# A change to a kernel

A Trainium2 kernel in raw Bass. Each change is traced through the code before it is run; then its result is given, and at the end why.

## The inputs

From the reference program:

~~~python
kernel_name = 'mk_adj_resnorm_d2_adj_r2_eb8da8'
~~~

The reference program's inputs, by name, type and shape:

~~~text
x: float32 [5120, 64]
adj: float32 [5120, 5120]
L0_gnn_W_u: float32 [64, 64]
L0_gnn_diag_u: float32 [2048]
L0_gnn_par_u: float32 [2]
L0_gnn_W_i: float32 [64, 64]
L0_gnn_diag_i: float32 [3072]
L0_gnn_par_i: float32 [2]
L0_gnn_ln_gamma: float32 [64]
L0_gnn_ln_beta: float32 [64]
L1_gnn_weight: float32 [4, 64, 64]
L1_gnn_bias: float32 [64]
~~~

## The kernel

This version passes the check below. Parts that the changes do not touch are left out, as marked.

~~~python
from contextlib import ExitStack
import concourse.bass as bass
from concourse import mybir
F32 = mybir.dt.float32
BF16 = mybir.dt.bfloat16
ALU = mybir.AluOpType
ACT = mybir.ActivationFunctionType
AX = mybir.AxisListType.X
P = 128
H = 64
PH = 2 * H
Q32 = 32
BANK = 512
PW = 256
# ... lines 15 to 26 stand in the diff
    N = adj.shape[0]
    NU = diag_u.shape[0]
    NB = N // P
    NG = N // BANK
    NJ = N // PW
    GB = BANK // P
    NS = NG // 2
    SB = 2 * GB
    UB = NU // P
    assert x.shape[1] == H and N % (2 * BANK) == 0 and NU % P == 0 and NG % 2 == 0 and NJ % 2 == 0
    assert (2 * NG) % TURNED == 0 and UB % 2 == 0
    with ExitStack() as ctx:
        def sb(name, shape, dt=F32):
            return ctx.enter_context(nc.sbuf_tensor(name, shape, dt))
        def sem(name):
            return ctx.enter_context(nc.semaphore(name))
        panel_size = NB * PW
        shared = sb("shared", [P, 2 * panel_size + NB * H + PB * SB * P])
        panels = [shared[:, k * panel_size:(k + 1) * panel_size].rearrange("p (b c) -> p b c", c=PW)
                  for k in range(2)]
        at = 2 * panel_size
        e = shared[:, at:at + NB * H].rearrange("p (b f) -> p b f", f=H)
        at += NB * H
        low_turned = shared[:, at:at + PB * SB * P].rearrange("p (cc b r) -> p b cc r", cc=PB, r=P)
        sums1 = shared[:, 0:N]
        sums2 = shared[:, N:2 * N]
        norm_squares = [shared[:, N + n * BANK:N + (n + 1) * BANK] for n in range(NS)]
        norm_terms = [shared[:, N + (NS + n) * BANK:N + (NS + n + 1) * BANK] for n in range(NS)]
        at = 2 * N
        r_start = shared[:, at:at + NB * H].rearrange("p (k f) -> p k f", f=H)
        at += NB * H
        p_turned = shared[0:H, at:at + BANK]
        at += BANK
        o_turned = shared[:, at:at + BANK]
        at += BANK
        terms = sb("terms", [P, NB, 3 * H])
        xq = sb("xq", [P, NB, H])
        tile_size = GB * BANK
        raw_base = sb("raw", [P, 2 * SPAN * tile_size])
        turned_base = sb("turned", [P, TURNED * tile_size])
        raw = [raw_base[:, k * tile_size:(k + 1) * tile_size] for k in range(RAW)]
        turned = [turned_base[:, k * tile_size:(k + 1) * tile_size] for k in range(TURNED)]
# ... lines 69 to 78 stand in the diff
        centres = sb("centres", [P, PH])
        both = sb("both", [P, H])
        zeros = sb("zeros", [P, BANK], BF16)
        t_sum = sb("t_sum", [P, PW])
        t_cols = sb("t_cols", [P, 2, PB * H])
        t_quart = sb("t_quart", [P, GB * H])
        scratch = sb("scratch", [P, 4, BANK])
        at_turned = [scratch[:, 2 + k, :] for k in range(AT)]
        squares = sb("squares", [P, BANK])
# ... lines 88 to 91 left out
        diag_rows = sb("diag_rows", [NB, P])
        diag = sb("diag", [P, NB])
# ... lines 94 to 98 left out
        rows = sb("rows", [P, 3, H])
        bias_column = sb("bias_column", [P, 1])
        banks = [ctx.enter_context(nc.psum_tensor(f"bank{i}", [P, BANK], F32)) for i in range(8)]
        h_bank = banks[0:NS]
# ... lines 103 to 113 left out
        xq_made = sem("xq_made")
        late_loaded = sem("late_loaded")
        zeroed = sem("zeroed")
        ident_made = sem("ident_made")
# ... lines 118 to 123 left out
        seg_loaded = [[sem(f"seg_loaded{k}_{s}") for s in range(NS)] for k in range(2)]
        seg_done = sem("seg_done")
        at_made = sem("at_made")
        at_copied = sem("at_copied")
        at_used = sem("at_used")
# ... lines 129 to 134 stand in the diff
        t_copied = sem("t_copied")
        t_combined = sem("t_combined")
        t_ready = sem("t_ready")
        t_quartered = sem("t_quartered")
# ... lines 139 to 143 left out
        pool_step = sem("pool_step")
# ... lines 145 to 147 left out
        raw_loaded = [sem(f"raw_loaded{k}") for k in range(RAW)]
        pair_loaded = [sem(f"pair_loaded{k}") for k in range(SLOTS)]
# ... lines 150 to 166 left out
        o_copied = sem("o_copied")
        out_summed = sem("out_summed")
        out_taken = sem("out_taken")
        out_made = sem("out_made")
# ... lines 171 to 180 stand in the diff
        FINISH = 4
        END3 = [sum(g + 1 for g in ROWS3[:i + 1]) for i in range(NG)]
        PAIR = 2 * NG
        first_rows = [(g, DOWN[k + i]) for k in range(0, NG, 2) for g in range(2) for i in range(2)]
        T2 = T1 + NG * NG
        late_tiles = sweep2 + sweep3
        row_end = {n: T1 + ((n + 1) * NG if n else PAIR - 2) for n in range(NG)}
# ... lines 188 to 192 left out
        def late_place(n):
            place = n % (TURNED + MORE_TURNED)
            if n >= TURNED + MORE_TURNED:
                return place, T2 + n - TURNED - MORE_TURNED
            return place, T2 - TURNED + place if place < TURNED else None
        all_tiles = first_rows + [(g, c) for g in range(2, NG) for c in DOWN] + late_tiles
        loads = []
        load_of = []
        for n, (g, c) in enumerate(all_tiles):
            if loads and loads[-1][0:2] == (g, c // SPAN):
                loads[-1] = (g, c // SPAN, n)
            else:
# ... lines 205 to 211 stand in the diff
            at_column = (window * NQ + q) * SPAN * P
            queue.dma_start(pairs[u % SLOTS][Q32 * q:Q32 * (q + 1), :].rearrange("p (b n) -> p b n", b=GB * NQ),
                            rows_of[:, :, at_column:at_column + SPAN * P]).then_inc(pair_loaded[u % SLOTS], DMA)
        def by_chunk(a, width):
            return a.rearrange("p (k f) -> p k f", f=width)
        def wide(a, count):
            return a.rearrange("p (k o) -> p k o", o=1).to_broadcast([P, count, H])
        def quarter(a, g, q):
            return a.rearrange("(w q c g j) f -> w g q j c f", q=NQ, c=GB, g=SPAN, j=Q32)[g // SPAN][g % SPAN][q]
        def chunk_order(a):
            return a.rearrange("p (q c j) -> p c q j", q=NQ, j=Q32)
        def split(a):
            return a.rearrange("p (c q j) -> p c q j", q=NQ, j=Q32)
        block = ctx.enter_context(nc.Block())
        @block.sync
        def _(sp):
            sp.dma_start(diag_rows[0:UB, :], diag_u.rearrange("(b p) -> b p", p=P)).then_inc(consts_loaded, DMA)
            sp.dma_start(diag_rows[UB:NB, :], diag_i.rearrange("(b p) -> b p", p=P)).then_inc(consts_loaded, DMA)
            sp.dma_start(e[:, :, :], x.rearrange("(b p) f -> p b f", p=P)).then_inc(x_loaded, DMA)
            sp.wait_ge(w_cleared, 1)
            for k, a in enumerate((W_u, W_i)):
                for half in range(2):
                    rows_of = slice(H * half, H * (half + 1))
                    sp.dma_start(w_pair[rows_of, k, rows_of], a).then_inc(consts_loaded, DMA)
            for k, a in enumerate((par_u, par_i)):
                sp.dma_start(par[:, 2 * k:2 * k + 2], a.rearrange("(o n) -> o n", o=1).to_broadcast([P, 2]))\
                    .then_inc(consts_loaded, DMA)
            seg_rows = adj.rearrange("(s b p) c -> s p b c", p=P, b=SB)
            tile_rows = adj.rearrange("(g b i) c -> g i b c", b=BANK // Q32, i=Q32)
            def load_layer0_tile(k, last, column):
                if last is not None:
                    sp.wait_ge(tile_turned, last + 1 + RAW)
                for q in (0, 2, 1, 3):
                    sp.dma_start(raw[k][Q32 * q:Q32 * (q + 1), :].rearrange("p (b c) -> p b c", c=P),
                                 tile_rows[2 * SEGS[k] + 1][:, :, bass.ds(column + P * q, P)])\
                        .then_inc(raw_loaded[k], DMA)
            def load_panel(slot, uses, column, tiles=(), first=False):
                for k, s in enumerate(SEGS):
# ... lines 250 to 274 stand in the diff
                    load_part(sp, u, q)
        @block.gpsimd
        def _(pool):
            nc.gpsimd.memset(ident[:, :], 0.0).then_inc(pool_step, 1)
            nc.gpsimd.memset(both[:, :], 0.0).then_inc(pool_step, 1)
            pool.wait_ge(pool_step, 2)
            nc.gpsimd.affine_select(out=ident[:, :], in_=ident[:, :], compare_op=ALU.not_equal, fill=1.0,
                                    base=0, pattern=[[-1, P]], channel_multiplier=1).then_inc(ident_made, 1)
            nc.gpsimd.affine_select(out=both[:, :], in_=both[:, :], compare_op=ALU.not_equal, fill=1.0,
                                    base=0, pattern=[[-1, H]], channel_multiplier=1).then_inc(pool_step, 1)
            pool.wait_ge(pool_step, 3)
# ... lines 286 to 291 stand in the diff
                    .then_inc(late_loaded, DMA)
# ... lines 293 to 309 stand in the diff
            for n, g in enumerate(ROWS3):
                pool.wait_ge(out_made, n + 1)
                for q in range(NQ):
                    pool.dma_start(quarter(out, g, q), by_chunk(scratch[Q32 * q:Q32 * (q + 1), 2 + n % 2, 0:GB * H], H))\
                        .then_inc(out_stored[n % 2], DMA)
            for k in range(2):
                pool.wait_ge(out_stored[k], DMA * NQ * (NG // 2))
        @block.vector
        def _(dve):
# ... lines 319 to 324 left out
            def remove_mean(a, count):
                mean = stats[:, 0, 0:count]
                chain(nc.vector.tensor_reduce(out=mean, in_=a, axis=AX, op=ALU.add))
                chain(nc.vector.tensor_scalar(mean, mean, 1.0 / H, None, ALU.mult))
                chain(nc.vector.tensor_tensor(a, a, wide(mean, count), ALU.subtract))
            def variance(squares_of, count):
                var = stats[:, 0, 0:count]
                chain(nc.vector.tensor_reduce(out=var, in_=squares_of, axis=AX, op=ALU.add))
                nc.vector.tensor_scalar(var, var, 1.0 / H, EPS, ALU.mult, ALU.add).then_inc(var_made, 1)
# ... lines 334 to 339 left out
            dve.sem_inc(tile_turned, RAW)
            nc.vector.memset(w_pair[:, :, :], 0.0).then_inc(w_cleared, 1)
            dve.wait_ge(consts_loaded, DMA * 8)
# ... lines 343 to 347 left out
            chain(nc.vector.tensor_copy(diag[:, :], t_bank[:, 0:NB]))
            dve.wait_ge(x_loaded, DMA)
            for s in SEGS:
                b = slice(s * SB, (s + 1) * SB)
                nc.vector.tensor_tensor(xq[:, b, :], e[:, b, :], wide(diag[:, b], SB), ALU.mult).then_inc(x_scaled, 1)
            for n, s in enumerate(SEGS):
                b = slice(s * SB, (s + 1) * SB)
                dve.wait_ge(e_product, n + 1)
                nc.vector.tensor_tensor(e[:, b, :], by_chunk(banks[n % 2][:, :], H), e[:, b, :], ALU.add)\
                    .then_inc(e_made, 1)
            def turn_pair_tile(n, place, last):
                u = load_of[n]
                dve.wait_ge(pair_loaded[u % SLOTS], DMA * NQ * (u // SLOTS + 1))
                if last is not None:
                    dve.wait_ge(tile_used, last + 1 + TURNED)
                part_of = pairs[u % SLOTS].rearrange("p (b c g i) -> p g b c i", c=GB, g=SPAN, i=Q32)
                nc.vector.transpose(turned[place].rearrange("p (c b i) -> p b c i", c=GB, i=Q32),
                                    part_of[:, all_tiles[n][1] % SPAN]).then_inc(tile_turned, 1)
            def turn_tile(slot, loads, place, last):
# ... lines 367 to 373 stand in the diff
                if 0 in quadrants:
                    dve.wait_ge(low_used, j)
                low = panels[slot][:, SEGS[-1] * SB:(SEGS[-1] + 1) * SB, :].rearrange("p b (cc c) -> p b cc c", c=P)
                for q in quadrants:
                    for c in range(NQ):
                        last = nc.vector.transpose(
                            low_turned[Q32 * c:Q32 * (c + 1), :, :, Q32 * q:Q32 * (q + 1)],
                            low[Q32 * q:Q32 * (q + 1), :, :, Q32 * c:Q32 * (c + 1)])
                if NQ - 1 in quadrants:
                    last.then_inc(low_made, 1)
            def turn_across(slot, j):
                dve.wait_ge(spread_made, j)
# ... lines 386 to 391 stand in the diff
                        last = nc.vector.tensor_copy(t_quart[Q32 * q:Q32 * (q + 1), c * H:(c + 1) * H],
                                                     t_cols[Q32 * c:Q32 * (c + 1), q // PB, q % PB * H:(q % PB + 1) * H])
                last.then_inc(t_quartered, 1)
# ... lines 395 to 401 stand in the diff
                dve.wait_ge(xq_step, g * 3 + 2)
                nc.vector.tensor_tensor(part, part, wide(mean, GB), ALU.subtract).then_inc(xq_step, 1)
                dve.wait_ge(xq_step, g * 3 + 3)
            def beside_panel(slot, j, m):
# ... lines 406 to 418 stand in the diff
                beside()
# ... lines 420 to 427 stand in the diff
            dve.wait_ge(ident_made, 2)
            centre, centre_gamma = by_chunk(centres[:, 0:H], H), by_chunk(centres[:, H:PH], H)
            chain(nc.vector.tensor_copy(centres[:, 0:H], both[:, :]))
            remove_mean(centre, 1)
            chain(nc.vector.tensor_tensor(centre_gamma, centre, rows[:, 0:1, :], ALU.mult))
            remove_mean(centre_gamma, 1)
            chain(nc.vector.tensor_tensor(w[:, 0, :], w[:, 0, :], both[:, :], ALU.add))
            remove_mean(w[:, :, :], 4)
            remove_mean(rows[:, 2:3, :], 1)
            chain(nc.vector.memset(bias_column[:, :], 0.0))
            chain(nc.vector.tensor_tensor(squares[0:H, 0:H], rows[0:H, 2, :], both[0:H, :], ALU.mult))
            chain(nc.vector.tensor_reduce(out=bias_column[0:H, :], in_=squares[0:H, 0:H], axis=AX, op=ALU.add))
# ... lines 440 to 445 left out
            nc.vector.tensor_scalar(w_sums3[:, :], w[:, 3, :], 2.0, None, ALU.mult).then_inc(weights_made, 1)
            with dve.Fori(NG - 1 - NG // 2, NG - 1) as m:
                def center_two():
# ... lines 449 to 455 stand in the diff
            quarter_t(NG - 1)
            turn_low(1, NJ, range(NQ - 1))
            def norm_step(n, step):
                y, sq = by_chunk(norm_terms[n], H), by_chunk(squares[:, :], H)
                k = slice(2 * SEGS[n] * GB, 2 * (SEGS[n] + 1) * GB)
# ... lines 461 to 463 left out
                elif step == 1:
                    chain(nc.vector.tensor_tensor(y, y, inverse_root(2 * GB), ALU.mult))
                elif step == 2:
                    chain(nc.vector.tensor_tensor(y, y, xq[:, k, :], ALU.add))
                    chain(nc.vector.tensor_tensor(sq, y, y, ALU.mult))
                elif step == 3:
                    variance(sq, 2 * GB)
                else:
                    if n == 1:
                        dve.wait_ge(tile_used, TURNED + T1)
                        dve.wait_ge(spread_used, NJ + 1)
                    nc.vector.tensor_tensor(terms[:, k, 0:H], y, inverse_root(2 * GB), ALU.mult).then_inc(normed, 1)
            def sweep1_tile(n, g, c):
                if g == c and g >= 2:
                    dve.wait_ge(diag_used, g - 1)
                turn_pair_tile(n, place1(g, c, n), T1 + n - TURNED)
# ... lines 480 to 520 left out
            def late_tile(n):
                place, last = late_place(n)
                if last is None and place >= TURNED:
                    dve.wait_ge(diag_used, NG - TURNED + 1 + place - TURNED)
                turn_pair_tile(NG * NG + n, place, last)
            def finish(n):
                y, sq = by_chunk(scratch[:, 2 + n % 2, 0:GB * H], H), by_chunk(squares[:, 0:GB * H], H)
                if n >= 2:
                    dve.wait_ge(out_stored[n % 2], DMA * NQ * (n // 2))
# ... lines 530 to 532 left out
                nc.vector.tensor_tensor(y, halves[:, :, H:PH], y, ALU.add).then_inc(out_taken, 1)
# ... lines 534 to 556 left out
        @block.scalar
        def _(act):
            for n in range(NS):
# ... lines 560 to 562 left out
                nc.scalar.copy(scratch[:, n % 2, :], turn_bank[n % 2][:, :]).then_inc(x_copied, 1)
            act.sem_inc(at_copied, 2)
            act.sem_inc(spread_made, 1)
            def copy_turned(i, before):
# ... lines 567 to 581 stand in the diff
                nc.scalar.copy(t_sum[:, :], t_bank[:, 0:PW]).then_inc(t_copied, 1)
                act.wait_ge(t_combined, j + 1)
                nc.scalar.copy(t_cols[:, slot, :], t_bank[:, PW:PW + PB * H]).then_inc(t_ready, 1)
# ... lines 585 to 591 stand in the diff
            nc.scalar.activation(stats[:, 1, 0:1], ident[:, 0:1], ACT.Sqrt)
            layer0_panel(1, 1)
            with act.Fori(1, NJ // 2) as two:
                layer0_panel(0, two * 2)
                layer0_panel(1, two * 2 + 1)
            def take_h(n, s):
# ... lines 598 to 603 stand in the diff
                    act.wait_ge(low_used, NJ + 1)
                rows_of = h_bank[s][:, :].rearrange("p (q c g i) -> p g c q i", q=2, c=GB, g=SPAN)
                for g in range(SPAN):
                    last = nc.scalar.copy(scratch[:, n % 2, g * PW:(g + 1) * PW]
                                          .rearrange("p (c q i) -> p c q i", c=GB, q=2), rows_of[:, g])
                last.then_inc(h_copied, 1)
            def take_y(n, s):
                act.wait_ge(h_turned, n + 1)
                for g, bank in enumerate((h_bank[s], t_bank)):
                    part = slice(g * PW, (g + 1) * PW)
                    nc.scalar.activation(by_chunk(norm_squares[n][:, part], H), by_chunk(bank[:, :], PH)[:, :, 0:H],
                                         ACT.Square)
                    last = nc.scalar.copy(by_chunk(norm_terms[n][:, part], H), by_chunk(bank[:, :], PH)[:, :, H:PH])
                last.then_inc(y_copied, 1)
            def root(n, count):
                act.wait_ge(var_made, n + 1)
                nc.scalar.activation(stats[:, 1, 0:count], stats[:, 0, 0:count], ACT.Sqrt).then_inc(root_made, 1)
# ... lines 621 to 631 stand in the diff
                    load_part(act, u, q)
                issued[0] += 1
            def load_through(used):
# ... lines 635 to 664 stand in the diff
            take_y(NS - 1, SEGS[-1])
            for n in range(4, 2 * NS):
                load_through(n // 2 * 5 + n % 2 * 3 - 9)
                root(n, 2 * GB)
            def take_row(n, parity, kept):
                load_through(row_end[n] - T1)
                act.wait_ge(tile_used, TURNED + row_end[n])
                nc.scalar.copy(split(scratch[:, parity, :]), chunk_order(sum_bank[parity][:, :])).then_inc(row_copied, 1)
                if kept is not None:
                    act.wait_ge(row_copied, n + 1)
                    nc.scalar.copy(kept, scratch[:, parity, :]).then_inc(row_kept, 1)
            def take_q(g, parity):
                load_through(row_end[g] - T1)
# ... lines 678 to 681 left out
                nc.scalar.copy(sums1[0:H, g * BANK:(g + 1) * BANK], scratch[0:H, parity, :]).then_inc(row_kept, 1)
            def take_u(g, parity):
# ... lines 684 to 687 left out
                nc.scalar.copy(sums1[H:P, g * BANK:(g + 1) * BANK], scratch[H:P, parity, :]).then_inc(row_kept, 1)
# ... lines 689 to 691 left out
            for row in range(2, NG):
# ... lines 693 to 695 left out
                act.wait_ge(tile_used, row * (NG - 1) + (TURNED + T1 + NG))
# ... lines 697 to 699 left out
            for i, g in enumerate(DOWN[1:]):
                take_row(ROWS1 + i, i % 2, sums2[:, g * BANK:(g + 1) * BANK])
# ... lines 702 to 708 left out
            for i in range(NG):
# ... lines 710 to 716 left out
                for j in done:
                    load_through(START3 + END3[j] + FINISH)
                    root(2 * NS + j, GB)
                take_row(ROWS2 + i, (ROWS2 + i) % 2, None)
            take_output(NG - 1)
            root(2 * NS + NG - 1, GB)
        @block.tensor
        def _(pe):
# ... lines 725 to 730 stand in the diff
            pe.wait_ge(consts_loaded, DMA * 8)
            nc.tensor.transpose(t_bank[:, 0:NB], diag_rows[:, :], ident[0:NB, 0:NB]).then_inc(diag_turned, 1)
            def turn_x(n, s):
# ... lines 734 to 736 left out
                for c in range(SB // 2):
                    b = s * SB + 2 * c
                    last = nc.tensor.transpose(turn_bank[n % 2][:, c * P:(c + 1) * P],
                                               xq[:, b:b + 2, :].rearrange("p k f -> p (k f)"), ident[:, :])
                last.then_inc(x_turned, 1)
            def multiply_x(n, s):
# ... lines 743 to 745 left out
                for c in range(SB // 2):
                    items = int(s * SB + 2 * c >= UB)
# ... lines 748 to 750 left out
            turn_x(0, SEGS[0])
            for n, s in enumerate(SEGS):
                if n + 1 < NS:
                    turn_x(n + 1, SEGS[n + 1])
# ... lines 755 to 767 left out
            UNITS = [(k, cc) for k in range(NS) for cc in range(PB)]
            def turn_blocks(slot, k, cc, before):
                i = k * PB + cc
                pe.wait_ge(at_copied, before + (i + 1))
# ... lines 772 to 774 left out
                last.then_inc(at_made, 1)
            def add_h(slot, k, cc, before, stop):
                i = k * PB + cc
                pe.wait_ge(at_copied, before + (i + 3))
                nc.tensor.matmul(h_bank[SEGS[k]][0:H, :], t_cols[:, slot, cc * H:(cc + 1) * H], at_turned[i % AT],
                                 start=False, stop=stop, skip_group_check=True).then_inc(at_used, 1)
            def add_h_low(slot, cc, j, stop):
                if cc == 0:
                    pe.wait_ge(low_made, j)
                for gg in range(2):
                    last = nc.tensor.matmul(h_bank[SEGS[-1]][H * gg:H * (gg + 1), :],
                                            t_cols[:, slot, cc * H:(cc + 1) * H],
                                            low_turned[:, gg * GB:(gg + 1) * GB, cc, :],
                                            start=False, stop=stop, skip_group_check=True)
                if cc == PB - 1:
                    last.then_inc(low_used, 1)
            def add_h_spread(slot, cc, j, stop):
                if cc == 0:
                    pe.wait_ge(spread_made, j + 1)
                for gg in range(2):
                    last = nc.tensor.matmul(h_bank[SEGS[ACROSS]][H * gg:H * (gg + 1), :],
                                            t_cols[:, slot, cc * H:(cc + 1) * H],
                                            spread[:, cc, gg * GB:(gg + 1) * GB, :],
# ... lines 798 to 808 stand in the diff
            def combine_t(j):
                pe.wait_ge(t_copied, j + 1)
                for cc in range(PB):
                    last = nc.tensor.matmul(t_bank[:, PW + cc * H:PW + (cc + 1) * H], t_sum[:, cc * P:(cc + 1) * P],
                                            both[:, :], start=True, stop=True)
# ... lines 814 to 832 stand in the diff
                    if u == 0:
                        pe.wait_ge(t_ready, j)
                    if cc == 0:
                        pe.wait_ge(seg_loaded[slot][SEGS[k]], loads)
# ... lines 837 to 846 stand in the diff
                last = add_t(0, k, 0, 1)
            last.then_inc(t_summed, 1)
            pe.wait_ge(zeroed, 1)
            for s in SEGS:
                nc.tensor.matmul(h_bank[s][:, :], zeros[:, 0:P], zeros[:, :], start=True, stop=False,
                                 skip_group_check=True)
            combine_t(0)
            layer0_panel(1, 1, DMA)
            with pe.Fori(0, NJ // 2 - 1) as two:
                layer0_panel(0, two * 2 + 2, (two + 2) * DMA, two)
                layer0_panel(1, two * 2 + 3, (two + 2) * DMA, two)
            def turn_h(n, s):
# ... lines 859 to 861 left out
                for g, bank in enumerate((h_bank[s], t_bank)):
                    for c in range(GB):
                        for half in (slice(0, H), slice(H, P)):
                            last = nc.tensor.matmul(bank[half, c * P:(c + 1) * P],
                                                    scratch[half, n % 2, (g * GB + c) * H:(g * GB + c + 1) * H],
                                                    centres[half, :], start=True, stop=True)
                last.then_inc(h_turned, 1)
            pe.wait_ge(weights_made, 6)
            pe.wait_ge(t_ready, NJ)
            before = (NJ - 1) * ITEMS
            for u in range(len(UNITS) + 1):
                if u < ITEMS:
                    turn_blocks(1, *UNITS[u], before)
# ... lines 875 to 881 stand in the diff
                else:
                    add_h(1, k, cc, before, cc == PB - 1)
                    if u == 1:
                        pe.wait_ge(t_quartered, NG)
                    for c in range(cc * GB // PB, (cc + 1) * GB // PB):
                        add_h_tile(k, c, T1 - TILED + k, c == GB - 1)
                if cc == 0 and k >= 1:
                    turn_h(k - 1, SEGS[k - 1])
            def add_tile(t, place, c, parity, first, last_tile, columns, middle=None):
                pe.wait_ge(tile_turned, t + 1 + RAW)
                for i in range(GB):
                    if i == GB // 2 and middle:
                        middle()
                    last = nc.tensor.matmul(sum_bank[parity][:, :], terms[:, c * GB + i, columns],
                                            turned[place][:, i * BANK:(i + 1) * BANK],
                                            start=(first and i == 0), stop=(last_tile and i == GB - 1),
                                            skip_group_check=True)
                last.then_inc(tile_used, 1)
            def add_tile_halves(t, place, c, parity, first, last_tile, middle=None):
                pe.wait_ge(tile_turned, t + 1 + RAW)
# ... lines 902 to 928 left out
            def add_tile_p(t, place, c, parity, first, middle=None, diag=None):
                pe.wait_ge(tile_turned, t + 1 + RAW)
# ... lines 931 to 941 left out
            def fold(row, parity):
                pe.wait_ge(odd_copied, row - 1)
                pe.wait_ge(fold_cleared, 1)
                nc.tensor.matmul(sum_bank[parity][0:H, :], both[:, :], squares[:, :], start=False, stop=False,
                                 skip_group_check=True)
            def sweep1_row(row, parity, tile):
                pe.wait_ge(u_copied, row - 1)
                nc.tensor.matmul(sum_bank[parity][:, :], zeros[:, 0:P], zeros[:, :], start=True, stop=False,
                                 skip_group_check=True)
                for k, c in enumerate(DOWN):
                    place = place1(row, c, k)
# ... lines 953 to 976 left out
            pe.wait_ge(zeroed, 2)
# ... lines 978 to 1008 left out
            def output_sums(i, g):
                at = slice(g * BANK, (g + 1) * BANK)
# ... lines 1011 to 1073 left out
~~~

## The check

Each version is built for the chip and then run in the instruction-level simulator with its race detector on. The run must end, and the outputs must be finite and agree with the reference within bounds. A version can fail by a data race, a semaphore race, a deadlock, NaN or inf, wrong values, a read of memory that it has not written, or a refusal by the build. The simulator fills memory that was never written with NaN and refuses most reads of bytes that still belong to an earlier tile.

## Change 1, to the kernel above

~~~diff
--- before.py
+++ after.py
@@ -15,12 +15,13 @@
 PB = PW // P
 NQ = P // Q32
 EPS = 1e-5
-RAW = 3
+RAW = 2
 TURNED = 2
 MORE_TURNED = 2
 AT = 2
 SPAN = 2
 SLOTS = 4
+BESIDE = 2
 ACROSS = 3
 DMA = 16
 def resnorm_chebyshev(nc, x, adj, W_u, diag_u, par_u, W_i, diag_i, par_i, gamma, beta, weight, bias, out):
@@ -69,10 +70,11 @@
         terms_flat = terms.rearrange("p k f -> p (k f)")
         across = terms_flat[:, 0:tile_size].rearrange("p (cc c b i) -> p cc c b i", cc=PB, c=NQ, i=Q32)
         spread = terms_flat[:, tile_size:2 * tile_size].rearrange("p (cc b r) -> p cc b r", cc=PB, r=P)
-        turned0 = turned + [terms_flat[:, 2 * tile_size:3 * tile_size]]
         pair_size = SPAN * tile_size
-        pairs = [raw_base[:, 0:pair_size], raw_base[:, pair_size:2 * pair_size],
-                 shared[:, at + pair_size:at + 2 * pair_size], shared[:, at:at + pair_size]]
+        beside = raw_base[:, pair_size:pair_size + tile_size].rearrange("p (cc c b i) -> p cc c b i", cc=PB, c=NQ, i=Q32)
+        moved = raw_base[:, pair_size + tile_size:2 * pair_size].rearrange("p (cc b r) -> p cc b r", cc=PB, r=P)
+        pairs = [raw_base[:, 0:pair_size], shared[:, at + pair_size:at + 2 * pair_size], shared[:, at:at + pair_size],
+                 raw_base[:, pair_size:2 * pair_size]]
         turned += [shared[:, at + 2 * pair_size:at + 2 * pair_size + tile_size],
                    xq.rearrange("p k f -> p (k f)")[:, 0:tile_size]]
         ident = sb("ident", [P, P])
@@ -129,6 +131,9 @@
         low_made = sem("low_made")
         low_used = sem("low_used")
         across_made = sem("across_made")
+        beside_made = sem("beside_made")
+        beside_moved = sem("beside_moved")
+        beside_used = sem("beside_used")
         spread_made = sem("spread_made")
         spread_used = sem("spread_used")
         t_summed = sem("t_summed")
@@ -171,10 +176,10 @@
         out_stored = [sem(f"out_stored{k}") for k in range(2)]
         SEGS = [NS - 1 - k for k in range(NS)]
         DOWN = [NG - 1 - k for k in range(NG)]
-        TILED = ACROSS
+        TILED = BESIDE
         ITEMS = TILED * PB
         T1 = TILED * NG
-        assert TILED == RAW and TILED == NS - 2 and TILED * GB == 2 * ITEMS and ITEMS % AT == 0
+        assert TILED == RAW and TILED == NS - 3 and TILED * GB == 2 * ITEMS and ITEMS % AT == 0
         sweep2 = [(g, c) for g in DOWN for c in range(NG - 1, g, -1)]
         ROWS3 = [g for k in range(NG // 2) for g in (NG - 1 - k, k)]
         sweep3 = [(g, c) for g in ROWS3 for c in range(g, -1, -1)]
@@ -205,7 +210,7 @@
                 loads.append((g, c // SPAN, n))
             load_of.append(len(loads) - 1)
         def free_after(u):
-            return T1 + loads[u - SLOTS][2] if u >= SLOTS else (T1 - 2, T1 - 1, None, None)[u]
+            return T1 + loads[u - SLOTS][2] if u >= SLOTS else (T1 - 1, None, None, None)[u]
         def load_part(queue, u, q):
             g, window, _ = loads[u]
             rows_of = adj.rearrange("(w b g i) n -> w g i b n", b=GB * NQ, g=SPAN, i=Q32)[g // SPAN][g % SPAN]
@@ -250,25 +255,27 @@
                     if k < TILED:
                         sp.wait_ge(seg_done, (uses * 2 + slot) * TILED + (k + 1))
                     elif not first:
-                        sp.wait_ge(across_made if k == ACROSS else low_made, uses * 2 + (slot - 1))
+                        sp.wait_ge({BESIDE: beside_made, ACROSS: across_made}.get(k, low_made), uses * 2 + (slot - 1))
                     sp.dma_start(panels[slot][:, s * SB:(s + 1) * SB, :], seg_rows[s][:, :, bass.ds(column, PW)])\
                         .then_inc(seg_loaded[slot][s], DMA)
                     if k in (1, 3) and k // 2 < len(tiles):
                         load_layer0_tile(*tiles[k // 2])
             load_panel(0, 0, 0, first=True)
-            load_panel(1, 0, PW, [(0, None, 0), (1, None, 0)], first=True)
+            load_panel(1, 0, PW, [(0, None, 0)], first=True)
             with sp.Fori(2, NJ // 2 + 1) as pair:
                 end = sp.snap(pair * BANK)
-                load_panel(0, pair - 1, end - 2 * PW, [(2, (pair - 1) * TILED - 4, end - 2 * BANK)])
-                load_panel(1, pair - 1, end - PW, [(k, (pair - 1) * TILED + (k - TILED), end - BANK)
-                                                   for k in range(2)])
-            load_layer0_tile(2, T1 - 1 - TILED, (NG - 1) * BANK)
+                load_panel(0, pair - 1, end - 2 * PW, [(1, (pair - 1) * TILED - 3, end - 2 * BANK)])
+                load_panel(1, pair - 1, end - PW, [(0, (pair - 1) * TILED - TILED, end - BANK)])
+            load_layer0_tile(1, T1 - 1 - TILED, (NG - 1) * BANK)
             for u in range(len(loads)):
-                if u == 2:
-                    sp.wait_ge(at_made, (NJ - 1) * ITEMS + 2 * PB)
-                elif u == 3:
+                if u == 1:
+                    sp.wait_ge(at_made, NJ * ITEMS)
+                elif u == 2:
                     sp.wait_ge(at_made, NJ * ITEMS)
                     sp.wait_ge(across_made, NJ)
+                    sp.wait_ge(beside_made, NJ)
+                elif u == 3:
+                    sp.wait_ge(beside_used, NJ + 1)
                 else:
                     sp.wait_ge(tile_turned, free_after(u) + 1 + RAW)
                 for q in (1, 0):
@@ -286,6 +293,17 @@
             nc.gpsimd.affine_select(out=both[:, :], in_=both[:, :], compare_op=ALU.not_equal, fill=1.0,
                                     base=-H, pattern=[[-1, H]], channel_multiplier=1).then_inc(ident_made, 1)
             nc.gpsimd.memset(zeros[:, :], 0.0).then_inc(zeroed, 1)
+            pool.sem_inc(beside_moved, 1)
+            def move_beside(j):
+                pool.wait_ge(beside_made, j)
+                pool.wait_ge(beside_used, j)
+                for q in range(NQ):
+                    for c in range(NQ):
+                        last = nc.gpsimd.tensor_copy(moved[Q32 * c:Q32 * (c + 1), :, :, Q32 * q:Q32 * (q + 1)],
+                                                     beside[Q32 * q:Q32 * (q + 1), :, c, :, :])
+                last.then_inc(beside_moved, 1)
+                pool.wait_ge(beside_moved, j + 1)
+            move_beside(1)
             pool.wait_ge(t_ready, 1)
             for k, a in enumerate((gamma, beta, bias)):
                 pool.dma_start(rows[:, k, :], a.rearrange("(o f) -> o f", o=1).to_broadcast([P, H]))\
@@ -293,17 +311,27 @@
             for k in range(2):
                 pool.dma_start(w[H * k:H * (k + 1), :, :], weight.rearrange("k i o -> i k o"))\
                     .then_inc(late_loaded, DMA)
-            for g in range(NG):
-                for q in range(NQ):
+            for j in range(2, NQ + 2):
+                move_beside(j)
+                for g in range(NG):
+                    q = j - 2
                     pool.dma_start(xq[Q32 * q:Q32 * (q + 1), g * GB:(g + 1) * GB, :], quarter(x, g, q))\
                         .then_inc(xq_loaded, DMA)
+            move_beside(NQ + 2)
             pool.wait_ge(late_loaded, DMA * 5)
             pool.wait_ge(xq_loaded, DMA * NG * NQ)
-            nc.gpsimd.tensor_tensor(out=xq[:, :, :], in0=xq[:, :, :], in1=xq[:, :, :], op=ALU.add)\
-                .then_inc(pool_step, 1)
-            pool.wait_ge(pool_step, 4)
-            nc.gpsimd.tensor_tensor(out=xq[:, :, :], in0=xq[:, :, :],
-                                    in1=rows[:, 1:2, :].to_broadcast([P, NB, H]), op=ALU.add).then_inc(xq_made, 1)
+            for half in range(2):
+                move_beside(NQ + 3 + half)
+                part = xq[:, half * NB // 2:(half + 1) * NB // 2, :]
+                nc.gpsimd.tensor_tensor(out=part, in0=part, in1=part, op=ALU.add).then_inc(pool_step, 1)
+            pool.wait_ge(pool_step, 5)
+            for half in range(2):
+                move_beside(NQ + 5 + half)
+                part = xq[:, half * NB // 2:(half + 1) * NB // 2, :]
+                nc.gpsimd.tensor_tensor(out=part, in0=part, in1=rows[:, 1:2, :].to_broadcast([P, NB // 2, H]),
+                                        op=ALU.add).then_inc(xq_made, 1)
+            for j in range(NQ + 7, NJ + 1):
+                move_beside(j)
             pool.wait_ge(tile_used, TURNED + T1)
             pool.wait_ge(spread_used, NJ + 1)
             nc.gpsimd.memset(terms[:, :, H:3 * H], 0.0).then_inc(zeroed, 1)
@@ -367,7 +395,7 @@
                 dve.wait_ge(raw_loaded[slot], loads)
                 if last is not None:
                     dve.wait_ge(tile_used, last + 1 + TURNED)
-                nc.vector.transpose(turned0[place].rearrange("p (c b i) -> p b c i", c=GB, i=Q32),
+                nc.vector.transpose(turned[place].rearrange("p (c b i) -> p b c i", c=GB, i=Q32),
                                     raw[slot].rearrange("p (b c i) -> p b c i", c=GB, i=Q32))\
                     .then_inc(tile_turned, 1)
             def turn_low(slot, j, quadrants=range(NQ)):
@@ -386,6 +414,11 @@
                 segment = panels[slot][:, SEGS[ACROSS] * SB:(SEGS[ACROSS] + 1) * SB, :]
                 nc.vector.transpose(across.rearrange("p cc c b i -> p b (cc c) i"),
                                     segment.rearrange("p b (c i) -> p b c i", i=Q32)).then_inc(across_made, 1)
+            def turn_beside(slot, j):
+                dve.wait_ge(beside_moved, j)
+                segment = panels[slot][:, SEGS[BESIDE] * SB:(SEGS[BESIDE] + 1) * SB, :]
+                nc.vector.transpose(beside.rearrange("p cc c b i -> p b (cc c) i"),
+                                    segment.rearrange("p b (c i) -> p b c i", i=Q32)).then_inc(beside_made, 1)
             def quarter_t(m):
                 for q in range(NQ):
                     for c in range(GB):
@@ -395,7 +428,7 @@
             def center_xq(g):
                 part = xq[:, bass.ds(g * GB, GB), :]
                 mean = stats[:, 0, 0:GB]
-                dve.wait_ge(xq_made, 1)
+                dve.wait_ge(xq_made, 2)
                 nc.vector.tensor_reduce(out=mean, in_=part, axis=AX, op=ALU.add).then_inc(xq_step, 1)
                 dve.wait_ge(xq_step, g * 3 + 1)
                 nc.vector.tensor_scalar(mean, mean, 1.0 / H, None, ALU.mult).then_inc(xq_step, 1)
@@ -406,13 +439,13 @@
                 dve.wait_ge(t_ready, j)
                 if m is not None:
                     quarter_t(m)
+                turn_beside(slot, j)
                 turn_across(slot, j)
                 turn_low(slot, j)
             def turn_first_tiles(group):
-                for k in range(2):
-                    turn_tile(k, group * (DMA * NQ) + DMA * NQ, k, group * TILED + (k - TILED))
+                turn_tile(0, group * (DMA * NQ) + DMA * NQ, 0, group * TILED - TILED)
             def turn_last_tile(group):
-                turn_tile(2, group * (DMA * NQ) + DMA * NQ, 2, group * TILED - 1)
+                turn_tile(1, group * (DMA * NQ) + DMA * NQ, 1, group * TILED - 1)
             def beside_group(m, beside=lambda: None):
                 beside_panel(1, m * 2 + 2, m)
                 turn_last_tile(m)
@@ -420,8 +453,7 @@
                 beside_panel(0, m * 2 + 3, None)
                 turn_first_tiles(m + 1)
             beside_panel(0, 1, None)
-            for k in range(2):
-                turn_tile(k, DMA * NQ, k, None)
+            turn_tile(0, DMA * NQ, 0, None)
             with dve.Fori(0, NG - 1 - NG // 2) as m:
                 beside_group(m)
             dve.wait_ge(late_loaded, DMA * 5)
@@ -449,7 +481,9 @@
                     for k in range(2):
                         center_xq(m * 2 + (k - 2 * (NG - 1 - NG // 2)))
                 beside_group(m, center_two)
-            turn_tile(2, DMA * NQ * NG, 2, T1 - 1 - TILED)
+            dve.wait_ge(seg_loaded[1][SEGS[BESIDE]], DMA * (NJ // 2))
+            turn_beside(1, NJ)
+            turn_tile(1, DMA * NQ * NG, 1, T1 - 1 - TILED)
             dve.wait_ge(seg_loaded[1][SEGS[ACROSS]], DMA * (NJ // 2))
             turn_across(1, NJ)
             dve.wait_ge(t_ready, NJ)
@@ -567,15 +601,15 @@
                 act.wait_ge(at_made, before + (i + 1))
                 act.wait_ge(at_used, before + (i + 1))
                 nc.scalar.copy(at_turned[i % AT], turn_bank[i % 2][:, :]).then_inc(at_copied, 1)
-            def spread_across(i, j):
-                if i == 1:
+            def spread_across(j, first, end):
+                if first == 0:
                     act.wait_ge(across_made, j)
                     act.wait_ge(spread_used, j)
-                blocks = [(q, c) for q in range(NQ) for c in range(NQ)]
-                for q, c in blocks[3 * i - 3:3 * i if i < ITEMS - 1 else len(blocks)] if i else ():
+                for block in range(first, end):
+                    q, c = block // NQ, block % NQ
                     last = nc.scalar.copy(spread[Q32 * c:Q32 * (c + 1), :, :, Q32 * q:Q32 * (q + 1)],
                                           across[Q32 * q:Q32 * (q + 1), :, c, :, :])
-                if i == ITEMS - 1:
+                if end == NQ * NQ:
                     last.then_inc(spread_made, 1)
             def keep_t(slot, j):
                 act.wait_ge(t_summed, j + 1)
@@ -585,7 +619,9 @@
             def layer0_panel(slot, j):
                 for i in range(ITEMS):
                     copy_turned(i, (j - 1) * ITEMS)
-                    spread_across(i, j)
+                    if i == ITEMS - 2:
+                        spread_across(j, 0, 3)
+                spread_across(j, 3, NQ * NQ)
                 keep_t(slot, j)
             keep_t(0, 0)
             act.wait_ge(ident_made, 2)
@@ -598,6 +634,8 @@
                 if n < TILED:
                     act.wait_ge(at_used, AT + (NJ - 1) * ITEMS + (n + 1) * PB)
                     act.wait_ge(tile_used, TURNED + T1 - TILED + n + 1)
+                elif n == BESIDE:
+                    act.wait_ge(beside_used, NJ + 1)
                 elif n == ACROSS:
                     act.wait_ge(spread_used, NJ + 1)
                 else:
@@ -621,11 +659,14 @@
             issued = [0]
             def load_next():
                 u = issued[0]
-                if u == 2:
-                    act.wait_ge(at_made, (NJ - 1) * ITEMS + 2 * PB)
-                elif u == 3:
+                if u == 1:
+                    act.wait_ge(at_made, NJ * ITEMS)
+                elif u == 2:
                     act.wait_ge(at_made, NJ * ITEMS)
                     act.wait_ge(across_made, NJ)
+                    act.wait_ge(beside_made, NJ)
+                elif u == 3:
+                    act.wait_ge(beside_used, NJ + 1)
                 else:
                     act.wait_ge(tile_turned, free_after(u) + 1 + RAW)
                 for q in (3, 2):
@@ -635,30 +676,28 @@
                 while issued[0] < len(loads) and loads[issued[0] - SLOTS][2] <= used:
                     load_next()
             load_next()
-            load_next()
             before = (NJ - 1) * ITEMS
             copy_turned(0, before)
             copy_turned(1, before)
-            spread_across(1, NJ)
             copy_turned(2, before)
             take_h(0, SEGS[0])
-            spread_across(2, NJ)
+            spread_across(NJ, 0, 4)
             copy_turned(3, before)
             take_y(0, SEGS[0])
             load_next()
-            spread_across(3, NJ)
-            copy_turned(4, before)
+            load_next()
+            spread_across(NJ, 4, 8)
             root(0, 2 * GB)
             take_h(1, SEGS[1])
-            spread_across(4, NJ)
-            copy_turned(5, before)
+            spread_across(NJ, 8, 12)
             take_y(1, SEGS[1])
+            root(1, 2 * GB)
+            spread_across(NJ, 12, NQ * NQ)
+            take_h(2, SEGS[2])
             load_next()
-            root(1, 2 * GB)
-            spread_across(5, NJ)
-            for k in range(2, TILED + 1):
-                take_h(k, SEGS[k])
-                take_y(k, SEGS[k])
+            take_y(2, SEGS[2])
+            take_h(3, SEGS[3])
+            take_y(3, SEGS[3])
             take_h(NS - 1, SEGS[-1])
             for n in range(2, 4):
                 root(n, 2 * GB)
@@ -725,6 +764,7 @@
             pe.sem_inc(seg_done, 2 * TILED)
             pe.sem_inc(low_used, 1)
             pe.sem_inc(spread_used, 1)
+            pe.sem_inc(beside_used, 1)
             pe.sem_inc(at_used, AT)
             pe.sem_inc(tile_used, TURNED)
             pe.wait_ge(ident_made, 2)
@@ -798,11 +838,21 @@
                                             start=False, stop=stop, skip_group_check=True)
                 if cc == PB - 1:
                     last.then_inc(spread_used, 1)
+            def add_h_moved(slot, cc, j, stop):
+                if cc == 0:
+                    pe.wait_ge(beside_moved, j + 1)
+                for gg in range(2):
+                    last = nc.tensor.matmul(h_bank[SEGS[BESIDE]][H * gg:H * (gg + 1), :],
+                                            t_cols[:, slot, cc * H:(cc + 1) * H],
+                                            moved[:, cc, gg * GB:(gg + 1) * GB, :],
+                                            start=False, stop=stop, skip_group_check=True)
+                if cc == PB - 1:
+                    last.then_inc(beside_used, 1)
             def add_h_tile(k, c, t, stop):
                 if c == 0:
                     pe.wait_ge(tile_turned, t + (1 + RAW))
                 last = nc.tensor.matmul(h_bank[SEGS[k]][H:P, :], t_quart[:, c * H:(c + 1) * H],
-                                        turned0[k][:, c * BANK:(c + 1) * BANK],
+                                        turned[k][:, c * BANK:(c + 1) * BANK],
                                         start=False, stop=stop, skip_group_check=True)
                 if c == GB - 1:
                     last.then_inc(tile_used, 1)
@@ -814,19 +864,11 @@
                 last.then_inc(t_combined, 1)
             def layer0_panel(slot, j, loads, group=None):
                 before = (j - 1) * ITEMS
-                def add(u):
-                    k, cc = UNITS[u]
-                    if k < TILED:
-                        add_h(1 - slot, k, cc, before, False)
-                    piece = u + slot * ITEMS - (1 - slot)
-                    if group is not None and slot * ITEMS <= piece < (slot + 1) * ITEMS:
-                        if piece == 0:
+                def add_piece(piece):
+                    if group is not None and 0 <= piece < ITEMS:
+                        if slot == 0 and piece == 0:
                             pe.wait_ge(t_quartered, group + 1)
-                        add_h_tile(piece // GB, piece % GB, group * TILED + piece // GB, False)
-                    if k == ACROSS:
-                        add_h_low(1 - slot, cc, j, False)
-                    elif k > ACROSS:
-                        add_h_spread(1 - slot, cc, j, False)
+                        add_h_tile(slot, piece, group * TILED + slot, False)
                 for u, (k, cc) in enumerate(UNITS):
                     if u < ITEMS:
                         turn_blocks(1 - slot, k, cc, before)
@@ -837,10 +879,16 @@
                     last = add_t(slot, k, cc, PB, seg_done if cc == PB - 1 and k < TILED else None)
                     if u == len(UNITS) - 1:
                         last.then_inc(t_summed, 1)
-                    if u > 0:
-                        add(u - 1)
-                add(len(UNITS) - 1)
+                    if 1 <= u <= ITEMS:
+                        add_h(1 - slot, *UNITS[u - 1], before, False)
+                    add_piece(u - 2 + slot)
+                for cc in range(PB):
+                    add_h_spread(1 - slot, cc, j, False)
                 combine_t(j)
+                for cc in range(PB):
+                    add_h_low(1 - slot, cc, j, False)
+                for cc in range(PB):
+                    add_h_moved(1 - slot, cc, j, False)
             for k in range(NS):
                 pe.wait_ge(e_made, k + 1)
                 pe.wait_ge(seg_loaded[0][SEGS[k]], DMA)
@@ -875,7 +923,9 @@
                 if u == 0:
                     continue
                 k, cc = UNITS[u - 1]
-                if k == ACROSS:
+                if k == BESIDE:
+                    add_h_moved(1, cc, NJ, cc == PB - 1)
+                elif k == ACROSS:
                     add_h_spread(1, cc, NJ, cc == PB - 1)
                 elif k > ACROSS:
                     add_h_low(1, cc, NJ, cc == PB - 1)
~~~

### Trace

1. Hunks in order.
- RAW 3→2; BESIDE=2 added.
- `turned0` removed; `beside`, `moved` carved from the upper half of `raw_base`; `pairs` reordered, that half is now slot 3.
- Semaphores `beside_made`, `beside_moved`, `beside_used`.
- TILED=BESIDE; assert `TILED == NS - 3`.
- `free_after` first entries (T1-1, None, None, None).
- SP: segment k=2 waits `beside_made`; one layer-0 tile per panel; new waits for pair loads 1 to 3.
- Pool: `move_beside`, interleaved with xq loads and halved xq arithmetic.
- DVE: `turned[place]`, `turn_beside`, `xq_made` 2, one tile per `turn_first_tiles`, tail changed.
- ACT: `spread_across` by ranges, `take_h` BESIDE branch, `load_next` waits, tail reordered.
- PE: `beside_used` starts at 1, `add_h_moved`, `turned[k]`, panel loop reordered, last loop.

2. Sizes. The old assert gave NS-2=3, so NS=5, NG=10, NJ=20, N=5120, NB=40. New values: TILED=2=NS-3, GB=4, PB=2, ITEMS=4, TILED*GB=8=2*ITEMS, T1=20, SEGS=[4,3,2,1,0]. The assert holds. tile_size=2048, pair_size=4096, `raw_base` has 8192 columns: raw[0..1] take 0:4096, `beside` 4096:6144, `moved` 6144:8192. No allocation grows. Pool operands are SBUF only and start at partitions 0, 32, 64, 96.

3. The beside chain. `turn_beside(slot, j)` waits `beside_moved >= j`; Pool adds 1 at the start and 1 per move, so value j means move j-1 is done. `move_beside(j)` waits `beside_made >= j` and `beside_used >= j` (initial 1 plus j-1 uses). `add_h_moved` waits `beside_moved >= j+1`. Pool calls j=1, 2..5, 6, 7..8, 9..10, 11..20: twenty. DVE calls `beside_panel` with j=1, then 2m+2 and 2m+3 for m=0..8 (2..19), then `turn_beside(1, NJ)`: twenty. PE uses j=1..19 in panels and NJ in the last loop, so `beside_used` ends at 21=NJ+1. The counts agree.

4. Does `last.then_inc(beside_moved, 1)` cover all sixteen Pool copies? The Trainium skill, GPSIMD Engine Reference, states that an instruction completes when reads and writes are done on all eight cores, and that each core takes instructions in turn; it warns only about one Pool instruction reading what another core just wrote. The sixteen copies read `beside` and write disjoint blocks of `moved`, so none reads another's output. The trailing `pool.wait_ge(beside_moved, j + 1)` separates moves.

5. Panel reload. `turn_beside(slot, j)` reads panel j-1, segment 2, after `t_ready >= j`, which follows PE's wait on that segment's load. SP loading panel p waits `beside_made >= uses*2+slot-1` = p-1, the turn that read panel p-2 in the same slot. For p=2: 1; for p=19: 18. PE's `add_t` read of panel p-2 precedes `t_ready >= p-1`, hence that increment. The tail turn waits `seg_loaded[1][2] >= 160`, ten loads. Ordered.

6. Layer-0 tiles. Tile t=2g+k uses raw[k] and turned[k]. `load_layer0_tile` waits `tile_turned >= last+3`, meaning tile `last` is turned. pair=2: raw[1] last=-1 (value 2, the initial count), raw[0] last=0 for tile 2. pair=3: raw[1] last=1 for tile 3. Final call: last=17 for tile 19. DVE waits `tile_used >= last+3`: tile 2g waits on 2g-2, tile 2g+1 on 2g-1, tile 19 on 17, each the previous reader of that place. PE's `add_piece(u-2+slot)` with ten units yields pieces 0..3, tile 2g+slot. Columns: raw[1] at pair p reads `end-2*BANK`, group p-2; raw[0] reads group p-1. Both match.

7. Is there a wait cycle with Pool in it? Panel j on PE ends with `combine_t(j)` before `add_h_low` and `add_h_moved`, so `t_ready` j+1 does not depend on move j. `turn_beside(j)` needs move j-1, which needs PE panel j-1 finished... only its predecessor: `beside_used >= j-1` is panel j-2. `xq_made` reaches 2 after `move_beside(10)`. DVE first calls `center_xq` at m=4, after `beside_panel(1, 10)`, so `beside_made` is 10 by then; move 10 needs PE panel 9, which needs tile 7 (turned at m=3), low 9 and spread 9, all earlier. DVE waits `late_loaded` after j=9; those DMAs issue after move 1. ACT `spread_across(j)` waits `spread_used >= j`, given before `combine_t(j-1)`. PE tile 2g in panel 2g+2 is turned after `beside_panel(0, 2g+1)`, and `t_quartered` g+1 comes from `beside_panel(1, 2g+2)` after `t_ready >= 2g+2`. No cycle appears.

8. `t_cols[:, slot]` reuse: `add_h_low` and `add_h_moved` now follow `combine_t(j)`. Panel j reads slot 1-slot; `keep_t(j+1)` overwrites it after `t_combined >= j+2`, a later matmul. The Trainium skill, TensorE: Matmul & The Clock Gate, states matmuls end in program order, so this closes. `t_quart` rewritten at m+1 after `t_ready >= 2m+4`, from `combine_t(2m+3)`, which follows tile 2m+1's pieces.

9. Tail order on ACT against PE's last loop. PE: unit u turns blocks, then adds UNITS[u-1]; `turn_h(k-1)` follows (k,0). Order: h0, h1 need copies 0..3; (2,0) moved, `turn_h(1)`; (3,0) spread waits `spread_made >= 21`, then `turn_h(2)`. ACT: `take_y(1)` needs `turn_h(1)`, which needs move 20 (Pool, independent); `spread_across(NJ, 12, 16)` precedes `take_h(2)` and `take_y(2)`. `spread_across(NJ,0,4)` needs `across_made >= 20`: DVE turns tile 19 first, needing `tile_used` of tile 17 (panel 19). `load_next` u=0 waits `tile_turned >= 22`, which needs panel 19, move 19, SP's loads and the DVE steps ahead of `turn_across(1,NJ)`. `take_h(0)` waits tile 18 used, which needs `t_quartered >= 10`, after `turn_across(1,NJ)` needing `spread_made >= 20`, already given. No cycle.

10. Pair slots. `at` = 2N+2560+1024 = 13824. Slot 1 is shared 17920:22016; slot 2 is 13824:17920. Panel 1 begins at 10240, segments are 2048 wide: segment 1 12288:14336, 2 14336:16384, 3 16384:18432, 4 18432:20480, then e from 20480. Slot 1 overlaps segments 3, 4 and e; segment 3 is turned by units 2, 3, so `at_made >= NJ*ITEMS`=80 covers it, and PE's reads of e precede in order. Slot 2 overlaps segments 1, 2, 3, and waits `at_made`, `across_made`, `beside_made`; `add_t` reads precede the PE transposes behind `at_made`. Slot 0 waits tile 19 turned. Slot 3 waits `beside_used >= 21`, which follows move 20 reading `beside`. `load_through` sees issued=4 after four `load_next` calls. Each overwrite is ordered.

11. Dropped `tile_used` role: `terms` written by `norm_step` n=0 into k=32..39 columns, flat 6144 onward, clear of `across` and `spread` (0:4096); n=1 keeps its waits. Sweep tiles on turned[0..1] wait `T1+n-TURNED` = 18, 19. xq DMA into bytes PE read earlier follows `t_ready >= 1`. `pool_step` reaches 5 after two doublings. Lines 480 to 520 and 689 to 716, which fix the later DVE/ACT interleave with `root` and any counts tied to RAW, are left out.

12. Weighing. The printed lines show matching counts, ordered overwrites and no wait cycle. The riskiest new access is PE reading `moved` on a single increment after sixteen Pool copies, closed by `pe.wait_ge(beside_moved, j + 1)`; next is the DMA into slot 3, closed by `wait_ge(beside_used, NJ + 1)`. The forecast is a pass, with residual risk in the unprinted tail.

Verdict before the run: it passes the check (chance of passing: 77 in 100).

### Result

The version failed with a data race.

~~~text
RaceCondition: Serialization hazard (Pool instruction with Q7 core 2 writing SBUF partitions 32-47 then Pool instruction with Q7 core 0 writing SBUF partitions 32-47): the earlier instruction is Pool instruction #169 and engine Pool is only synchronized with Pool instructions through #168 when the current instruction issues; two Q7 cores both reading, or both writing, the same 16 SBUF partitions at the same time can corrupt data and hang the Pool engine (seen on trn2 hardware). Make the Pool engine wait for the earlier instruction's completion before it issues the current one.
Earlier instruction:
I-731 :  PL TensorTensor wait:S[beside_moved]>=8 out=[dt.float32@xq_set:[[2560, 128], [1, 1280]]] in=[dt.float32@xq_set:[[2560, 128], [1, 1280]], dt.float32@xq_set:[[2560, 128], [1, 1280]]] op=AluOpType.add  update:S[pool_step]++1
Current instruction:
I-735 :  PL TensorCopy out=[dt.float32@raw_set+268288:[[8192, 32], [128, 16], [1, 32]]] in=[dt.float32@raw_set+4352:[[8192, 32], [1024, 2], [1, 256]]] 
~~~

## Trying a fix

The message names two Pool instructions. I-731 is the doubling of `xq` columns 0 to 1279 over 128 partitions, issued after `move_beside(7)` ended with its wait for 8. I-735 is a copy of `move_beside(8)`: 268288 = 32 * 8192 + 6144, so it writes `moved` from partition 32, with q=0, c=1. Cores are counted from the operand's start, so core 0 writes partitions 32-47 there while core 2 may still write them in I-731. The changed loop calls `move_beside` again with no wait on `pool_step`. The second loop has the same slip: its additions precede moves 10 and 11 without a wait on `xq_made`. A repair must wait for each `xq` operation before the next move, most directly in the two loops: counts 4 and 5, then 1 and 2.

~~~diff
--- before.py
+++ after.py
@@ -325,5 +325,5 @@
                 part = xq[:, half * NB // 2:(half + 1) * NB // 2, :]
                 nc.gpsimd.tensor_tensor(out=part, in0=part, in1=part, op=ALU.add).then_inc(pool_step, 1)
-            pool.wait_ge(pool_step, 5)
+                pool.wait_ge(pool_step, 4 + half)
             for half in range(2):
                 move_beside(NQ + 5 + half)
@@ -331,4 +331,5 @@
                 nc.gpsimd.tensor_tensor(out=part, in0=part, in1=rows[:, 1:2, :].to_broadcast([P, NB // 2, H]),
                                         op=ALU.add).then_inc(xq_made, 1)
+                pool.wait_ge(xq_made, 1 + half)
             for j in range(NQ + 7, NJ + 1):
                 move_beside(j)
~~~

`pool_step` stands at 3 before the doublings, so they raise it to 4 and 5; `xq_made` rises to 1 and 2. Each wait asks only for an increment that Pool has already issued, so no cycle arises, and later increments follow the wait. Moves already end with their own wait, and the first move follows the `zeros` memset through `zeroed` and `t_ready`. The remaining risk is a second fault in the reordered tail, whose DVE part is left out. Chance of passing: 82 in 100.

The patched version passed the check.

The run confirms that, with both waits in place, the check finds no further fault, the left-out DVE tail included; the patched version was not run on a chip. The patch cures the fault. It keeps the beside path and its interleaving, and gives up only the overlap of the first doubling with the copies of move 8 and of the first addition with those of move 10. The words that a repair must wait for each `xq` operation before the next move were too strong where they call for new waits. The old `pool.wait_ge(pool_step, 5)` already stood between the second doubling and move 9. Move 11 waits for `beside_made` 11, which DVE gives only after `center_xq` has waited for `xq_made` 2, so the second addition was already ordered before it. Nothing in the failing version orders the first addition before the copies of move 10, since DVE gives `beside_made` 10 before `center_xq` waits. The waits were not tested apart.

## Why change 1 failed

The rule comes from the message: two Q7 cores must not both read, or both write, the same 16 partitions at once, even in different tensors.

Before change 1, the `xq` arithmetic had no partition-moving copy behind it. Within a move, every copy starts at a multiple of 32 and spans 32 partitions, so cores 0 and 1 keep the same halves. The message reports corruption and hangs seen on trn2 hardware, so the failing version on a chip could give wrong data or hang.

The trace in hindsight. Step 4 went wrong. It closed on "it warns only about one Pool instruction reading what another core just wrote" and on "disjoint blocks of `moved`", as if disjoint bytes made consecutive Pool instructions safe. It compared the copies only with each other: "The trailing `pool.wait_ge(beside_moved, j + 1)` separates moves" covers a move followed by a `tensor_tensor`, not a `tensor_tensor` followed by a move.

Step 11 passed the spot with "`pool_step` reaches 5 after two doublings", without noting that this wait comes after `move_beside(8)`. The page cited in step 4 says that consecutive Pool instructions are no barrier between cores, which was reason enough to look for a wait there; the patched version supplies one.

The counts of steps 3 and 6 hold. Step 12's ranking missed this pair.

To carry over. When GpSimd compute instructions have operands that start at different partitions, look for an earlier one in which a different core reads, or writes, the same 16 partitions as the current one. If there is one, check that Pool has waited for its completion, directly or through another engine's semaphore, before the current one issues. Compare the 16-partition groups that each core touches in the two instructions, counted from each operand's start partition, not only their bytes.
